# A change to a kernel

A Trainium2 kernel in raw Bass. Each change is traced through the code before it is run; then its result is given, and at the end why.

## The kernel

This version passes the check below.

~~~python
from contextlib import ExitStack
import concourse.bass as bass
from concourse import mybir
ALU = mybir.AluOpType
ACT = mybir.ActivationFunctionType
F32 = mybir.dt.float32
F32R = mybir.dt.float32r
I32 = mybir.dt.int32
P = 128
SPARSE = 26
FEATS = SPARSE + 1
FPAD = 32
GCOLS = 28
D = 128
TILE = 128
TPI = 2
NB = TILE * TPI
QUADS = TILE // 4
STEPS = 4
QPS = QUADS // STEPS
PICKED = [1, 12, 13, 14, 16, 17, 18, 20]
GATHERED = [f for f in range(SPARSE) if f not in PICKED]
NP_, NGA = len(PICKED), len(GATHERED)
SLOTS = GATHERED + [SPARSE] + PICKED
ROWS, CHUNKS = 125, 8
OH_BUFS = 3
OH_GROUPS = [range(g, min(g + 2, NP_)) for g in range(0, NP_, 2)]
T_GROUPS = [range(g, min(g + 4, NGA + 1)) for g in range(0, NGA + 1, 4)]
NOH, NT = len(OH_GROUPS), len(T_GROUPS)
NGROUPS = NOH + TPI * NT
assert NGROUPS % 2 == 0
ENGINES = ["act" if n % 2 else "dve" for n in range(NGROUPS)]
def copied(engine, n):
    if n < 0:
        return copied(engine, n + NGROUPS) - ENGINES.count(engine)
    return ENGINES[:n + 1].count(engine)
def first_of(engine, groups):
    return next((n for n in groups if ENGINES[n] == engine), None)
FIRST_INTO = {e: [first_of(e, range(NOH, NOH + NT)), first_of(e, range(NOH + NT, NGROUPS)),
                  first_of(e, range(NOH))] for e in ("dve", "act")}
NOH_FIRST = {e: first_of(e, range(NGROUPS)) for e in ("dve", "act")}
ACT_BLOCKS, DVE_BLOCKS = (0, 1, 2), (3,)
def schedule(with_mlp):
    after = {0: [0, 1], 1: [2], 2: [3], 4: [4], 5: [5]}
    for k in range(NP_):
        yield "pick", k
        if with_mlp:
            for step in after.get(k, []):
                yield "mlp", step
def pair_blocks():
    return [
        (1, 0, 0, 16, 16, 11),
        (1, 0, 0, 8, 8, 8),
        (1, 0, 16, 8, 24, 3),
        (3, 8, 0, 4, 4, 4),
        (6, 4, 0, 2, 2, 2),
        (1, 0, 24, 2, 26, 1),
        (13, 2, 0, 1, 1, 1),
    ]
def pair_order():
    def row(f, g):
        f, g = sorted((SLOTS[f], SLOTS[g]))
        return f * (FEATS - 1) - f * (f - 1) // 2 + g - f - 1
    return [row(f0 + n * step + r, g0 + n * step + c)
            for blocks, step, f0, rows, g0, cols in pair_blocks()
            for n in range(blocks) for r in range(rows) for c in range(cols)]
NPAIRS = FEATS * (FEATS - 1) // 2
KC = 4
ZPAD = (KC - 1) * P
def dlrm_tower(nc, dense_x, ids, picked_ids, tables, w1_pairs, w1_dense, b1, w2, b2, w3, out):
    B = dense_x.shape[0]
    ITERS = B // (TILE * TPI)
    H1 = w1_pairs.shape[1]
    H2 = w2.shape[1]
    O1, O2 = H1 // P, H2 // P
    with ExitStack() as ctx:
        def sb(name, shape, dt=F32):
            return ctx.enter_context(nc.sbuf_tensor(name, shape, dt))
        def sem(name):
            return ctx.enter_context(nc.semaphore(name))
        idx = [sb(f"idx{t}", [P, SPARSE], I32) for t in range(TPI)]
        emb = [sb(f"emb{t}", [P, NGA + 1, D]) for t in range(TPI)]
        embT_all = sb("embT", [P, TPI, QUADS, 4, FPAD])
        embT = [embT_all[:, t] for t in range(TPI)]
        staged = embT_all.rearrange("p t q s f -> p (t q s f)")[0:ROWS, 0:NP_ * CHUNKS * D].rearrange(
            "p (k x) -> p k x", k=NP_)
        table_hi = sb("table_hi", [P, NP_, CHUNKS, D], F32R)
        table_lo = sb("table_lo", [P, NP_, CHUNKS, D], F32R)
        pids = sb("pids", [P, NP_, NB], I32)
        onehot = [sb(f"onehot{k}", [P, CHUNKS, NB], F32R) for k in range(OH_BUFS)]
        row_id = sb("row_id", [P, CHUNKS])
        row_int = sb("row_int", [P, CHUNKS], I32)
        denseT = sb("denseT", [P, NB])
        gram = [sb(f"gram{t}", [P, FEATS, QUADS]) for t in range(TPI)]
        gramT = [sb(f"gramT{t}", [P, FPAD, FPAD]) for t in range(TPI)]
        z = [sb(f"z{t}", [P, ZPAD]) for t in range(TPI)]
        zT = sb("zT", [P, KC - 1, NB])
        h1T = sb("h1T", [P, O1, NB])
        h2T = sb("h2T", [P, O2, NB])
        y_row = sb("y_row", [1, NB])
        w1_sb = sb("w1_sb", [P, KC, H1])
        w2_sb = sb("w2_sb", [P, O1, H2])
        w3_sb = sb("w3_sb", [P, O2])
        b1_sb = sb("b1_sb", [P, O1])
        b2_sb = sb("b2_sb", [P, O2])
        ident = sb("ident", [P, P])
        group_ps = [ctx.enter_context(nc.psum_tensor(f"group_ps{k}", [P, 512], F32)) for k in range(2)]
        gram_ps = [ctx.enter_context(nc.psum_tensor(f"gram_ps{k}", [P, 2, 512], F32)) for k in range(2)]
        mlp_ps = ctx.enter_context(nc.psum_tensor("mlp_ps", [P, 1024], F32))
        s_weights = sem("s_weights")
        s_zero = sem("s_zero")
        s_rows = sem("s_rows")
        s_staged = [sem(f"s_staged{k}") for k in range(NP_)]
        s_hi = sem("s_hi")
        s_lo = sem("s_lo")
        s_pids = sem("s_pids")
        s_rowid = sem("s_rowid")
        s_zpad = sem("s_zpad")
        s_onehot = sem("s_onehot")
        s_picked = sem("s_picked")
        s_ident0 = sem("s_ident0")
        s_ident = sem("s_ident")
        s_ids = [sem(f"s_ids{t}") for t in range(TPI)]
        s_dense = [sem(f"s_dense{t}") for t in range(TPI)]
        s_gathered = [sem(f"s_gathered{t}") for t in range(TPI)]
        s_gathering = sem("s_gathering")
        s_group = sem("s_group")
        s_out_dve = sem("s_out_dve")
        s_out_act = sem("s_out_act")
        s_gram = sem("s_gram")
        s_gout_act = sem("s_gout_act")
        s_gout_dve = sem("s_gout_dve")
        s_gramT = sem("s_gramT")
        s_z = sem("s_z")
        s_zt = sem("s_zt")
        s_zT = sem("s_zT")
        s_h1 = sem("s_h1")
        s_h1T = sem("s_h1T")
        s_h2 = sem("s_h2")
        s_h2T = sem("s_h2T")
        s_y = sem("s_y")
        s_yrow = sem("s_yrow")
        s_stored = sem("s_stored")
        ids_t = ids.rearrange("(n p) f -> n p f", p=TILE)
        dense_t = dense_x.rearrange("(n p) d -> n p d", p=TILE)
        out_t = out.rearrange("(n a b) o -> n a (b o)", a=1, b=NB)
        TPN = NGROUPS
        N_DVE, N_ACT = ENGINES.count("dve"), ENGINES.count("act")
        GSN = TPI * STEPS
        block = ctx.enter_context(nc.Block())
        @block.sync
        def _(sp):
            def load_ids(i, t):
                sp.dma_start(idx[t][:], ids_t[i * TPI + t]).then_inc(s_ids[t], 16)
            def load_dense(i, t):
                sp.dma_start(emb[t][:, NGA, :], dense_t[i * TPI + t]).then_inc(s_dense[t], 16)
            def load_pids(i):
                sp.dma_start(pids[:], picked_ids[i].partition_broadcast(P)).then_inc(s_pids, 16)
            def store(i):
                sp.wait_ge(s_yrow, i + 1)
                sp.dma_start(out_t[i], y_row[:]).then_inc(s_stored, 16)
            for t in range(TPI):
                load_ids(0, t)
                load_dense(0, t)
            load_pids(0)
            for k, f in enumerate(PICKED):
                rows = tables[f].rearrange("(p c) d -> p (c d)", c=CHUNKS)
                for p0, p1 in ((0, ROWS // 16 * 16), (ROWS // 16 * 16, ROWS)):
                    sp.dma_start(staged[p0:p1, k, :], rows[p0:p1]).then_inc(s_staged[k], 16)
            sp.dma_start(w1_sb[:, 0:KC - 2, :],
                         w1_pairs[0:(KC - 2) * P].rearrange("(c p) n -> p c n", p=P)).then_inc(s_weights, 16)
            sp.wait_ge(s_zero, 1)
            sp.dma_start(w1_sb[0:NPAIRS - (KC - 2) * P, KC - 2, :], w1_pairs[(KC - 2) * P:NPAIRS]).then_inc(s_weights, 16)
            sp.dma_start(w1_sb[:, KC - 1, :], w1_dense).then_inc(s_weights, 16)
            sp.dma_start(w2_sb[:], w2.rearrange("(c p) n -> p c n", p=P)).then_inc(s_weights, 16)
            with nc.allow_non_contiguous_dma(reason="small vectors"):
                sp.dma_start(w3_sb[:], w3.rearrange("(c p) n -> p (c n)", p=P)).then_inc(s_weights, 16)
                sp.dma_start(b1_sb[:], b1.rearrange("(c p) -> p c", p=P)).then_inc(s_weights, 16)
                sp.dma_start(b2_sb[:], b2.rearrange("(c p) -> p c", p=P)).then_inc(s_weights, 16)
            def refill(i, first):
                sp.wait_ge(s_onehot, i * NP_)
                load_pids(i)
                for t in range(TPI):
                    sp.wait_ge(s_gathered[t], i * (16 * NGA))
                    load_ids(i, t)
                    sp.wait_ge(s_group, i * NGROUPS + (NT * (t + 1) - TPI * NT))
                    load_dense(i, t)
                if not first:
                    store(i - 2)
            refill(1, True)
            with sp.Fori(2, ITERS) as i:
                refill(i, False)
            store(ITERS - 2)
            store(ITERS - 1)
            sp.wait_ge(s_stored, 16 * ITERS)
        @block.gpsimd
        def _(pool):
            nc.gpsimd.iota(row_int[:], pattern=[[1, CHUNKS]], base=0, channel_multiplier=CHUNKS).then_inc(s_rows, 1)
            nc.gpsimd.memset(ident[:], 0.0).then_inc(s_ident0, 1)
            pool.wait_ge(s_ident0, 1)
            nc.gpsimd.affine_select(out=ident[:], in_=ident[:], compare_op=ALU.not_equal, fill=1.0, base=0,
                                    pattern=[[-1, P]], channel_multiplier=1).then_inc(s_ident, 1)
            def gathers(i, first):
                for t in range(TPI):
                    pool.wait_ge(s_ids[t], i * 16 + 16)
                    if not first:
                        pool.wait_ge(s_group, i * NGROUPS + (NT * (t + 1) - TPI * NT))
                    pool.sem_inc(s_gathering, 1)
                    for n, f in enumerate(GATHERED):
                        nc.gpsimd.indirect_dma_start(
                            out=emb[t][:, n, :], out_offset=None, in_=tables[f],
                            in_offset=bass.IndirectOffsetOnAxis(ap=idx[t][:, f:f + 1], axis=0),
                        ).then_inc(s_gathered[t], 16)
            gathers(0, True)
            with pool.Fori(1, ITERS) as i:
                gathers(i, False)
        def wait_bank(eng, i, n, first):
            if first and n < 2:
                return
            engine = ENGINES[(n - 2) % NGROUPS]
            eng.wait_ge(*copies(i, n - 2, engine))
        def copies(i, n, engine):
            count = ENGINES.count(engine)
            return (s_out_dve if engine == "dve" else s_out_act), i * count + copied(engine, n)
        @block.tensor
        def _(pe):
            pe.wait_ge(s_ident, 1)
            def pick(i, k, first):
                g, n = k % 2, k // 2
                if g == 0:
                    wait_bank(pe, i, n, first)
                if first:
                    pe.wait_ge(s_hi, k + 1)
                    pe.wait_ge(s_lo, k + 1)
                pe.wait_ge(s_onehot, i * NP_ + k + 1)
                for part in (table_hi, table_lo):
                    for c in range(CHUNKS):
                        mm = pe.matmul(group_ps[n % 2][:, g * NB:(g + 1) * NB], part[0:ROWS, k, c, :],
                                       onehot[k % OH_BUFS][0:ROWS, c, :],
                                       start=(part is table_hi and c == 0), stop=(part is table_lo and c == CHUNKS - 1))
                mm.then_inc(s_picked, 1)
                if k in (OH_GROUPS[n][-1],):
                    pe.wait_ge(s_picked, i * NP_ + k + 1)
                    pe.sem_inc(s_group, 1)
            def transposes(i, t, first):
                pe.wait_ge(s_gathered[t], i * (16 * NGA) + 16 * NGA)
                pe.wait_ge(s_dense[t], i * 16 + 16)
                for g, slots in enumerate(T_GROUPS):
                    n = NOH + t * NT + g
                    wait_bank(pe, i, n, first)
                    for k, f in enumerate(slots):
                        mm = pe.transpose(group_ps[n % 2][:, k * P:(k + 1) * P], emb[t][:, f, :], ident[:])
                    mm.then_inc(s_group, 1)
            def gram_step(i, t, m, first):
                if m == 0:
                    for engine in ("dve", "act"):
                        pe.wait_ge(*copies(i, NOH + NT * (t + 1) - 1, engine))
                n = t * STEPS + m
                if not (first and n < 2):
                    pe.wait_ge(s_gout_act, i * GSN + (n - 1))
                    pe.wait_ge(s_gout_dve, i * GSN + (n - 1))
                for k in range(QPS):
                    q = m * QPS + k
                    bank = gram_ps[n % 2][:, k // 4, (k % 4) * 4 * GCOLS:(k % 4 + 1) * 4 * GCOLS]
                    mm = pe.matmul(bank, embT[t][:, q, :, :].rearrange("d s f -> d (s f)"),
                                   embT[t][:, q, :, 0:GCOLS], start=True, stop=True)
                mm.then_inc(s_gram, 1)
            def pairs(i, t):
                pe.wait_ge(s_z, i * TPI + t + 1)
                if t > 0:
                    pe.wait_ge(s_zT, i * TPI + t)
                for c in range(KC - 1):
                    mm = pe.transpose(mlp_ps[:, c * P:(c + 1) * P], z[t][:, c * P:(c + 1) * P], ident[:])
                mm.then_inc(s_zt, 1)
            def layer1(i, half, first):
                if half == 0:
                    pe.wait_ge(s_zT, i * TPI + TPI)
                elif not first:
                    pe.wait_ge(s_yrow, i)
                for o in range(half * 2, half * 2 + 2):
                    for c in range(KC):
                        rhs = zT[:, c, :] if c < KC - 1 else denseT[:]
                        mm = pe.matmul(mlp_ps[:, o * NB:(o + 1) * NB], w1_sb[:, c, o * P:(o + 1) * P], rhs,
                                       start=(c == 0), stop=(c == KC - 1))
                mm.then_inc(s_h1, 1)
            def layer2(i):
                pe.wait_ge(s_h1T, i * 2 + 2)
                for o in range(O2):
                    for c in range(O1):
                        mm = pe.matmul(mlp_ps[:, o * NB:(o + 1) * NB], w2_sb[:, c, o * P:(o + 1) * P], h1T[:, c, :],
                                       start=(c == 0), stop=(c == O1 - 1))
                mm.then_inc(s_h2, 1)
            def layer3(i):
                pe.wait_ge(s_h2T, i + 1)
                for c in range(O2):
                    mm = pe.matmul(mlp_ps[0:1, 512:512 + NB], w3_sb[:, c:c + 1], h2T[:, c, :],
                                   start=(c == 0), stop=(c == O2 - 1))
                mm.then_inc(s_y, 1)
            def mlp_steps(i, first):
                return [lambda: pairs(i, 0), lambda: pairs(i, 1), lambda: layer1(i, 0, first),
                        lambda: layer1(i, 1, first), lambda: layer2(i), lambda: layer3(i)]
            def iteration(i, before, first_mlp=False):
                first = before is None
                for where, what in schedule(not first):
                    if where == "mlp":
                        mlp_steps(before, first_mlp)[what]()
                    else:
                        pick(i, what, first)
                for t in range(TPI):
                    transposes(i, t, first)
                    for m in range(STEPS):
                        gram_step(i, t, m, first)
            iteration(0, None)
            pe.wait_ge(s_weights, 16 * 7)
            iteration(1, 0, True)
            with pe.Fori(2, ITERS) as i:
                iteration(i, i - 1)
            for step in mlp_steps(ITERS - 1, False):
                step()
        def take_group(engine, copy, i, n, first):
            name = ENGINES[n]
            done = s_out_dve if name == "dve" else s_out_act
            engine.wait_ge(s_group, i * NGROUPS + n + 1)
            tiles = range(TPI) if n < NOH else [(n - NOH) // NT]
            if not first and n in FIRST_INTO[name]:
                engine.wait_ge(s_gram, i * GSN + (STEPS * (tiles[-1] + 1) - GSN))
            if first and n == NOH_FIRST[name]:
                engine.wait_ge(s_zero, 3)
            if n < NOH:
                slots = [NGA + 1 + k for k in OH_GROUPS[n]]
                k = len(slots)
                src = group_ps[n % 2][:, 0:k * NB].rearrange("d (f t s q) -> d t f s q", f=k, t=TPI, s=4)
                for t in tiles:
                    last = copy(embT[t][:, :, :, slots[0]:slots[0] + k].rearrange("d q s f -> d f s q"), src[:, t])
            else:
                g, t = (n - NOH) % NT, tiles[0]
                slots = T_GROUPS[g]
                k = len(slots)
                last = copy(embT[t][:, :, :, slots[0]:slots[0] + k].rearrange("d q s f -> d f s q"),
                            group_ps[n % 2][:, 0:k * P].rearrange("d (f s q) -> d f s q", f=k, s=4))
                if NGA in slots:
                    if not first:
                        engine.wait_ge(s_h1, i * 2)
                    last = copy(denseT[:, t * TILE:(t + 1) * TILE], group_ps[n % 2][:, (k - 1) * P:k * P])
            last.then_inc(done, 1)
        def gram_view(t, s, m):
            return gram[t][32 * s:32 * s + FPAD, :, m * QPS:(m + 1) * QPS].rearrange("f g (h q) -> f h q g", h=2)
        def gram_block(n, s):
            return gram_ps[n % 2][32 * s:32 * s + FPAD, :, 0:16 * GCOLS].rearrange(
                "f h (q s g) -> f s h q g", s=4, g=GCOLS)[:, s, :, :, 0:FEATS]
        def block_view(m, blocks, step, f0, rows, g0, cols):
            flat = m.rearrange("p g f -> p (g f)")
            at = g0 * FPAD + f0
            if blocks == 1:
                v = m[:, g0:g0 + cols, f0:f0 + rows].rearrange("p (n g) f -> p n g f", n=1)
            else:
                v = flat[:, at:at + blocks * step * (FPAD + 1)].rearrange("p (n x) -> p n x", n=blocks)
                v = v[:, :, 0:cols * FPAD].rearrange("p n (g f) -> p n g f", f=FPAD)[:, :, :, 0:rows]
            return v.rearrange("p n g f -> p n f g")
        @block.scalar
        def _(act):
            def copy(o, x):
                return nc.scalar.activation(o, x, ACT.Copy)
            for k in range(NP_):
                act.wait_ge(s_staged[k], 32)
                copy(table_hi[0:ROWS, k].rearrange("p c d -> p (c d)"), staged[:, k, :]).then_inc(s_hi, 1)
            def gram_out(i, t, m, first):
                n = t * STEPS + m
                act.wait_ge(s_gram, i * GSN + n + 1)
                if m == 0 and not first:
                    act.wait_ge(s_gramT, i * TPI + (t + 1 - TPI))
                for s in ACT_BLOCKS:
                    last = copy(gram_view(t, s, m), gram_block(n, s))
                last.then_inc(s_gout_act, 1)
            def hidden1(i, half):
                act.wait_ge(s_h1, i * 2 + half + 1)
                for o in range(half * 2, half * 2 + 2):
                    last = nc.scalar.activation(h1T[:, o, :], mlp_ps[:, o * NB:(o + 1) * NB], ACT.Relu,
                                                bias=b1_sb[:, o:o + 1])
                last.then_inc(s_h1T, 1)
            def hidden2(i):
                act.wait_ge(s_h2, i + 1)
                for o in range(O2):
                    last = nc.scalar.activation(h2T[:, o, :], mlp_ps[:, o * NB:(o + 1) * NB], ACT.Relu,
                                                bias=b2_sb[:, o:o + 1])
                last.then_inc(s_h2T, 1)
            def y_out(i, first):
                act.wait_ge(s_y, i + 1)
                if not first:
                    act.wait_ge(s_stored, i * 16)
                copy(y_row[:], mlp_ps[0:1, 512:512 + NB]).then_inc(s_yrow, 1)
            def mlp_steps(i, first):
                return {2: lambda: hidden1(i, 0), 3: lambda: hidden1(i, 1), 4: lambda: hidden2(i),
                        5: lambda: y_out(i, first)}
            def iteration(i, before, first_mlp=False):
                first = before is None
                for where, what in schedule(not first):
                    if where == "mlp" and what >= 2:
                        mlp_steps(before, first_mlp)[what]()
                    if where == "pick" and what == OH_GROUPS[what // 2][-1] and ENGINES[what // 2] == "act":
                        take_group(act, copy, i, what // 2, first)
                for t in range(TPI):
                    for n in range(NOH + t * NT, NOH + (t + 1) * NT):
                        if ENGINES[n] == "act":
                            take_group(act, copy, i, n, first)
                    for m in range(STEPS):
                        gram_out(i, t, m, first)
            iteration(0, None)
            act.wait_ge(s_weights, 16 * 7)
            iteration(1, 0, True)
            with act.Fori(2, ITERS) as i:
                iteration(i, i - 1)
            for step in mlp_steps(ITERS - 1, False).values():
                step()
        @block.vector
        def _(dve):
            copy = nc.vector.tensor_copy
            nc.vector.memset(w1_sb[64:P, KC - 2, :], 0.0).then_inc(s_zero, 1)
            for t in range(TPI):
                nc.vector.memset(z[t][:, NPAIRS:ZPAD], 0.0).then_inc(s_zpad, 1)
            dve.wait_ge(s_rows, 1)
            copy(row_id[:], row_int[:]).then_inc(s_rowid, 1)
            dve.wait_ge(s_rowid, 1)
            def one_hot(i, k, first):
                if k == 0:
                    dve.wait_ge(s_pids, i * 16 + 16)
                if not (first and k < OH_BUFS):
                    dve.wait_ge(s_picked, i * NP_ + (k - OH_BUFS + 1))
                buf = onehot[k % OH_BUFS]
                for c in range(CHUNKS):
                    last = nc.vector.tensor_scalar(buf[0:ROWS, c, :], pids[0:ROWS, k, :], row_id[0:ROWS, c:c + 1],
                                                   None, ALU.is_equal)
                last.then_inc(s_onehot, 1)
            for k in range(OH_BUFS):
                one_hot(0, k, True)
            for k in range(NP_):
                dve.wait_ge(s_hi, k + 1)
                nc.vector.tensor_tensor(table_lo[0:ROWS, k].rearrange("p c d -> p (c d)"), staged[:, k, :],
                                        table_hi[0:ROWS, k].rearrange("p c d -> p (c d)"),
                                        ALU.subtract).then_inc(s_lo, 1)
            dve.wait_ge(s_lo, NP_)
            for t in range(TPI):
                nc.vector.memset(embT[t][:, :, :, FEATS:FPAD], 0.0).then_inc(s_zero, 1)
            def gram_out(i, t, m, first):
                n = t * STEPS + m
                dve.wait_ge(s_gram, i * GSN + n + 1)
                for s in DVE_BLOCKS:
                    last = copy(gram_view(t, s, m), gram_block(n, s))
                last.then_inc(s_gout_dve, 1)
            def compress(i, t, first):
                dve.wait_ge(s_gout_act, i * GSN + STEPS * (t + 1))
                dve.wait_ge(s_gout_dve, i * GSN + STEPS * (t + 1))
                nc.vector.transpose(gramT[t][:, 0:FEATS, :].rearrange("p g f -> p (g f)"),
                                    gram[t].rearrange("p g q -> p (g q)")).then_inc(s_gramT, 1)
                dve.wait_ge(s_gramT, i * TPI + t + 1)
                if not first:
                    dve.wait_ge(s_zt, i * TPI + (t + 1 - TPI))
                at = 0
                for blocks, step, f0, rows, g0, cols in pair_blocks():
                    n = blocks * rows * cols
                    last = copy(z[t][:, at:at + n].rearrange("p (n r c) -> p n r c", n=blocks, r=rows),
                                block_view(gramT[t], blocks, step, f0, rows, g0, cols))
                    at += n
                last.then_inc(s_z, 1)
            def pairs_out(i, t, first):
                dve.wait_ge(s_zt, i * TPI + t + 1)
                if t == 0 and not first:
                    dve.wait_ge(s_h1, i * 2)
                copy(zT[:, :, t * TILE:(t + 1) * TILE],
                     mlp_ps[:, 0:(KC - 1) * P].rearrange("p (c b) -> p c b", c=KC - 1)).then_inc(s_zT, 1)
            def iteration(i, before, first_mlp=False, last=False):
                first = before is None
                for where, what in schedule(not first):
                    if where == "mlp" and what < 2:
                        pairs_out(before, what, first_mlp)
                    if where == "pick":
                        if what == OH_GROUPS[what // 2][-1] and ENGINES[what // 2] == "dve":
                            take_group(dve, copy, i, what // 2, first)
                        if what + OH_BUFS < NP_:
                            one_hot(i, what + OH_BUFS, first)
                for t in range(TPI):
                    for n in range(NOH + t * NT, NOH + (t + 1) * NT):
                        if ENGINES[n] == "dve":
                            take_group(dve, copy, i, n, first)
                    for m in range(STEPS):
                        gram_out(i, t, m, first)
                    compress(i, t, first)
                    if t == 0 and not last:
                        for k in range(OH_BUFS):
                            one_hot(i + 1, k, False)
            iteration(0, None)
            iteration(1, 0, True)
            with dve.Fori(2, ITERS - 1) as i:
                iteration(i, i - 1)
            iteration(ITERS - 1, ITERS - 2, last=True)
            for t in range(TPI):
                pairs_out(ITERS - 1, t, False)
def kernel(**inputs):
    import numpy as np
    import concourse.bacc as bacc
    from concourse.bass_utils import run_bass_kernel_spmd
    nc = bacc.Bacc("TRN2", target_bir_lowering=False, num_devices=1)
    w1 = np.asarray(inputs["W_top1"])
    arrays = {
        "dense_x": inputs["r_dense_x"], "ids": inputs["ids"],
        "picked_ids": np.asarray(inputs["ids"]).reshape(-1, NB, SPARSE)[:, :, PICKED].transpose(0, 2, 1),
        **{f"tbl_{f}": inputs[f"tbl_{f}"] for f in range(SPARSE)},
        "w1_pairs": w1[np.array(pair_order())], "w1_dense": w1[NPAIRS:],
        "b1": inputs["b_top1"], "w2": inputs["W_top2"], "b2": inputs["b_top2"], "w3": inputs["W_top3"],
    }
    arrays = {k: np.ascontiguousarray(v) for k, v in arrays.items()}
    ap = {k: nc.dram_tensor(k, v.shape, mybir.dt.from_np(v.dtype), kind="ExternalInput").ap()
          for k, v in arrays.items()}
    out = nc.dram_tensor("y", (arrays["ids"].shape[0], 1), F32, kind="ExternalOutput").ap()
    dlrm_tower(nc, ap["dense_x"], ap["ids"], ap["picked_ids"], [ap[f"tbl_{f}"] for f in range(SPARSE)],
               ap["w1_pairs"], ap["w1_dense"], ap["b1"], ap["w2"], ap["b2"], ap["w3"], out)
    r = run_bass_kernel_spmd(nc, [arrays], core_ids=[0])
    return r.results[0]["y"]
~~~

## The check

Each version is built for the chip and then run in the instruction-level simulator with its race detector on. The run must end, and the outputs must be finite and agree with the reference within bounds. A version can fail by a data race, a semaphore race, a deadlock, NaN or inf, wrong values, a read of memory that it has not written, or a refusal by the build. The simulator fills memory that was never written with NaN and refuses most reads of bytes that still belong to an earlier tile.

## Change 1, to the kernel above

~~~diff
--- before.py
+++ after.py
@@ -87,6 +87,7 @@
         table_hi = sb("table_hi", [P, NP_, CHUNKS, D], F32R)
         table_lo = sb("table_lo", [P, NP_, CHUNKS, D], F32R)
         pids = sb("pids", [P, NP_, NB], I32)
+        pidf = sb("pidf", [P, NP_, NB], F32)
         onehot = [sb(f"onehot{k}", [P, CHUNKS, NB], F32R) for k in range(OH_BUFS)]
         row_id = sb("row_id", [P, CHUNKS])
         row_int = sb("row_int", [P, CHUNKS], I32)
@@ -114,6 +115,7 @@
         s_hi = sem("s_hi")
         s_lo = sem("s_lo")
         s_pids = sem("s_pids")
+        s_pidf = sem("s_pidf")
         s_rowid = sem("s_rowid")
         s_zpad = sem("s_zpad")
         s_onehot = sem("s_onehot")
@@ -424,11 +426,13 @@
             def one_hot(i, k, first):
                 if k == 0:
                     dve.wait_ge(s_pids, i * 16 + 16)
+                    copy(pidf[:], pids[:]).then_inc(s_pidf, 1)
+                    dve.wait_ge(s_pidf, i + 1)
                 if not (first and k < OH_BUFS):
                     dve.wait_ge(s_picked, i * NP_ + (k - OH_BUFS + 1))
                 buf = onehot[k % OH_BUFS]
                 for c in range(CHUNKS):
-                    last = nc.vector.tensor_scalar(buf[0:ROWS, c, :], pids[0:ROWS, k, :], row_id[0:ROWS, c:c + 1],
+                    last = nc.vector.tensor_scalar(buf[0:ROWS, c, :], pidf[0:ROWS, k, :], row_id[0:ROWS, c:c + 1],
                                                    None, ALU.is_equal)
                 last.then_inc(s_onehot, 1)
             for k in range(OH_BUFS):
~~~

### Trace

1. Hunks in order.
 - Hunk 1 adds SBUF tensor `pidf`, [128, 8, 256] F32, 8192 bytes per partition.
 - Hunk 2 adds semaphore `s_pidf`.
 - Hunk 3, in `one_hot` at k == 0, adds `copy(pidf[:], pids[:]).then_inc(s_pidf, 1)` and `dve.wait_ge(s_pidf, i + 1)`. All eight `tensor_scalar` inputs move from `pids[0:ROWS, k, :]` to `pidf[0:ROWS, k, :]`.

2. Space. Bytes per partition, taking H1 = 512 (two halves of two blocks) and H2 = 256 (outputs below column 512):
 - idx 208, emb 19456, embT 32768, tables 65536, pids 8192, onehot 24576: 150736.
 - row tensors 64, denseT 1024, gram 6912, gramT 8192, z 3072, zT 3072: running total 173072.
 - h1T 4096, h2T 2048, y_row 1024, w1 8192, w2 4096, w3 and biases 32, ident 512: 193072.
 - With `pidf`: 201264.
 The Trainium skill's SBUF page gives about 208 KiB usable, so about 11,500 remain. The semaphore list is around fifty names against the 256 on the core, of which some are reserved.

3. Operand legality. `copy` in the vector block is `nc.vector.tensor_copy`, bound on the block's first line, before `one_hot` is defined. It goes SBUF to SBUF, int32 to fp32, with both shapes [128, 8, 256]. `copy(row_id[:], row_int[:])` is already the same kind of cast. The later `tensor_scalar` has an fp32 stream, an fp32 [125, 1] pointer scalar and an F32R output. Both start at partition 0.

4. Does the copy read unwritten bytes? It reads all 128 partitions, while the old code read only 125. `load_pids` writes `pids[:]` from `picked_ids[i].partition_broadcast(P)`, so all 128 are filled. The copy stands after `dve.wait_ge(s_pids, i * 16 + 16)`: 16 for i = 0 and 32 for i = 1. Only one pids load is outstanding at a time, so the full count means landed data.

5. Read after write on `pidf`. DVE issue order alone is not enough, since same-engine reads can be stale. The wait on `s_pidf` sits between the copy and the first `tensor_scalar`. Calls with k == 0: the prologue has i = 0 (increment 1, wait 1). Iteration 0 calls `one_hot(1, 0)` (increment 2, wait 2), and iteration 1 calls it for 2 (increment 3, wait 3). In the Fori with i = 5 it is called for 6, with increment 7 and wait 7. The loop's last trip, ITERS - 2, calls it for ITERS - 1, with increment and wait ITERS. The last iteration skips it through `not last`. Each wait is met by exactly its own copy.

6. Write after read on `pidf`: can the copy for i + 1 overtake reads of `one_hot(i, 7)`? That call is issued at pick 4 and increments `s_onehot` to 8i + 8. PE waits for this value in `pick(i, 7)`, and only then produces the fourth group increment. NGROUPS is 4 + 2·5 = 14, and ENGINES[4] is "dve". DVE's group 4 waits for `s_group` at 14i + 5, whose last increment follows pick 7 on PE. That precedes compress(i, 0) and the copy, so every read has finished. `s_onehot` is attached only to the eighth `tensor_scalar`, but the DVE queue is strict FIFO, covering chunks 0..6.

7. Does the SP reload overwrite `pids` under the new reader? `refill(i)` waits for `s_onehot` at 8i. For i = 1 that is 8, reached only after `one_hot(0, 7)`. DVE had passed `s_pidf >= 1` before issuing any of those one-hots, so the copy's read of `pids` is complete. The same chain covers i = 6 at 48. All eight slices are now held in `pidf`, so nothing reads `pids` later.

8. New cycle? The copy needs `s_pids` only, the same prerequisite as before. The wait on `s_pidf` depends on the copy directly ahead of it. For i + 1, SP needs `s_onehot` at 8(i + 1), all issued before the call. SP's `store(i - 2)` comes after the load and needs only `s_yrow` i - 1, from MLP work one iteration earlier. No circle forms.

9. Values. Each table has 125·8 = 1000 rows, so ids up to 999 are exact in fp32, and `row_id` holds p·8 + c in fp32. The engine already converted the int32 stream to fp32 before comparing, so equality gives the same 0 or 1. `onehot`, its three buffers and their `s_picked` waits are untouched. The matmuls and PSUM banks see identical data.

10. Weighing. No fault was found. The riskiest access is the next iteration's rewrite of `pidf`; DVE's `s_group` wait for group 4 closes it through PE's `s_onehot` wait, and `dve.wait_ge(s_pidf, i + 1)` closes the fresh read. The forecast is that the version passes.

Verdict before the run: it passes the check (chance of passing: 95 in 100).

### Result

The version passed the check.

## Why change 1 passed

A near version failed with a data race:

~~~text
RaceCondition: Single-core race (core 0)
READ(pidf) without proper synchronization with prior op WRITE(pidf) which is DVE instruction #5, but this READ is only synchronized with DVE instructions through #4.
Prior Instruction I-1725 : DVE TensorCopy wait:S[s_pids]>=16 out=[dt.float32@pidf_set:[[2048, 128], [1, 2048]]] in=[dt.int32@pids_set:[[2048, 128], [1, 2048]]] 
[cut]
~~~

From that version to this one:

~~~diff
--- before.py
+++ after.py
@@ -116,4 +116,5 @@
         s_lo = sem("s_lo")
         s_pids = sem("s_pids")
+        s_pidf = sem("s_pidf")
         s_rowid = sem("s_rowid")
         s_zpad = sem("s_zpad")
@@ -426,5 +427,6 @@
                 if k == 0:
                     dve.wait_ge(s_pids, i * 16 + 16)
-                    copy(pidf[:], pids[:])
+                    copy(pidf[:], pids[:]).then_inc(s_pidf, 1)
+                    dve.wait_ge(s_pidf, i + 1)
                 if not (first and k < OH_BUFS):
                     dve.wait_ge(s_picked, i * NP_ + (k - OH_BUFS + 1))
~~~

The easiest place to break is the new same-engine read after write. `copy(pidf[:], pids[:])` writes `pidf`, and eight `tensor_scalar` instructions on the Vector engine then read it. The vector engine page says the drain between Vector instructions does not make such a read safe and that a semaphore does. Here the copy carries `.then_inc(s_pidf, 1)` and `dve.wait_ge(s_pidf, i + 1)` stands before the first reader. One copy runs per iteration, so the value needed is 1 for i = 0, 2 for i = 1, and ITERS for the last.

The near version had the bare copy. Its message names that write as DVE instruction #5, while the read is synchronized only through #4. The count fits the code: three memsets, the `row_id` copy covered by `dve.wait_ge(s_rowid, 1)`, then the `pidf` copy. The reader's line is cut; it is likely the first `tensor_scalar` of `one_hot(0, 0, True)`.

The rewrite for i + 1 is also ordered. PE's `pick(i, 7)` waits for `s_onehot` at 8i + 8 before it gives the fourth group increment, and DVE passes group 4 at `s_group` 14i + 5 before it issues that copy.

On a chip. No chip run of this version is shown, and a pass in the simulator leaves that open.

The trace in hindsight. The forecast was right. Step 5 decided it: it named the stale same-engine read and closed it with the `s_pidf` wait, the very lines missing in the version that raced. The recount gives the same 201264 bytes with `pidf` and about 11,500 left, 14 groups with group 4 on DVE, and `s_onehot` at 8 and 48 for the reloads at i = 1 and i = 6. The pass settles in the simulator the rewrite order of step 6, the `pids` reload of step 7 and the absence of a cycle in step 8. H1 and H2 in step 2 were inferred from the loop shapes, and ids up to 999 in step 9 from the table rearrangement, since the input shapes are not printed.

To carry over. When a cast into a new buffer is put in front of its readers on the Vector engine, check that the cast or a later Vector compute instruction increments a semaphore and that the engine waits for this iteration's count before the first read, or that an explicit drain stands between them. Then check what orders the next iteration's rewrite after the last reader.
